# A change to a kernel

A Trainium2 kernel in raw Bass. Each change is traced through the code before it is run; then its result is given, and at the end why.

## The inputs

From the reference program:

~~~python
kernel_name = 'mk_cond_resid_d2_seqx_r4_64bf8c'
~~~

The reference program's inputs, by name, type and shape:

~~~text
x: float32 [16, 256, 512]
cond_2048: float32 [16, 512]
L0_cond_W_emb: float32 [512, 1024]
L0_cond_b_emb: float32 [1024]
L0_cond_g_norm: float32 [512]
L0_cond_W_qkv: float32 [512, 1536]
L0_cond_g_q: float32 [32]
L0_cond_g_k: float32 [32]
L0_cond_W_out: float32 [512, 512]
L1_cond_W_ih: float32 [512, 1536]
L1_cond_W_hh: float32 [512, 1536]
L1_cond_b_ih: float32 [1536]
L1_cond_b_hh: float32 [1536]
~~~

## The kernel

This version passes the check below. Parts that the changes do not touch are left out, as marked.

~~~python
from contextlib import ExitStack
import concourse.bass as bass
from concourse import mybir
F32 = mybir.dt.float32
F32R = mybir.dt.float32r
BF16 = mybir.dt.bfloat16
ALU = mybir.AluOpType
ACT = mybir.ActivationFunctionType
AXX = mybir.AxisListType.X
NB = 16
T = 256
D = 512
NH = 16
DH = 32
KC = 4
# ... lines 16 to 47 stand in the diff
def pieces(t):
    for k in range(START[t], START[t + 1]):
        tt, p = 2 + k // (3 * GP), k % (3 * GP)
        yield tt, p // GP, p % GP, p == 20 and tt + 1 < NT
def nth(b, i, g):
    return 4 * b + 2 * (1 - g) + i
def cond_resid_kernel(nc, x, cond, W_emb, b_emb, g_norm, W_qkv, g_q, g_k, W_out, W_ih, W_hh, b_ih, b_hh, out):
    gscr = nc.dram_tensor("gscr", [NT, 128, 4, 3, 128], F32, kind="Internal").ap()
    xscr = nc.dram_tensor("xscr", [T, NB, D], F32, kind="Internal").ap()
    with ExitStack() as ctx:
        arena = ctx.enter_context(nc.sbuf_tensor("arena", [128, SPACE // 4], F32))
        base = [ADDR]
        def sb(name, shape, dt=F32):
            n = 2 if dt == BF16 else 4
            for k in shape[1:]:
                n *= k
            h = nc.alloc_sbuf_tensor_at(name, shape, dt, offset=base[0])
            base[0] += (n + 31) // 32 * 32
            assert base[0] <= ADDR + SPACE, name
            return h[:]
        ident = sb("ident", [128, 128])
# ... lines 69 to 72 left out
        ssx = sb("ssx", [128, 2])
        msx = sb("msx", [128, 2])
        rx = sb("rx", [128, 2])
        ssq = sb("ssq", [128, 2, NH])
# ... lines 77 to 93 stand in the diff
        xf = sb("xf", [128, 2, T])
        xh = [sb(f"xh{e}", [128, KC, T], F32R) for e in range(2)]
        xl = [sb(f"xl{e}", [128, KC, T], F32R) for e in range(2)]
        a_xb = base[0]
        xb = sb("xb", [128, 2, D])
        raw = sb("raw", [128, 2, D])
        a_wo = base[0]
        wo_h = sb("wo_h", [128, KC, D], F32R)
        a_wl = base[0]
        wo_l = sb("wo_l", [128, KC, D], F32R)
        a_oh = base[0]
        oh = sb("oh", [128, KC, T], F32R)
        ol = sb("ol", [128, KC, T], F32R)
        xres = sb("xres", [128, D])
        x1s = sb("x1s", [128, D])
        xsq = sb("xsq", [128, D])
        a_V = base[0]
        V = sb("V", [128, 2, 2, D])
# ... lines 112 to 120 stand in the diff
        cnat = sb("cnat", [NB, D])
        vnat = sb("vnat", [14, 128])
        condT = sb("condT", [128, KC, 32])
        E2 = sb("E2", [128, 2, NB])
        E = sb("E", [128, NB])
        assert base[0] <= a_qk
        base[0] = a_oh
        bhh = sb("bhh", [128, 3 * D])
        base[0] = a_wl
        wout = sb("wout", [128, KC, D])
        base[0] = a_w
# ... lines 132 to 135 left out
        assert base[0] <= a_wi
        base[0] = a_qk
# ... lines 138 to 140 left out
        assert base[0] <= a_xb
        base[0] = a_wo
        nat1 = sb("nat1", [128, 3, D])
        assert base[0] <= a_wo + 16384
        nat = [nat0, nat1]
        GI = [GI0, GI1]
        base[0] = a_V
        outG = sb("outG", [128, 2, ST, 128])
        assert base[0] <= a_sq
        base[0] = a_P
        v_rz, v_v, v_w, v_n, v_c, v_h = (sb(f"v{k}", [128, 2, 128 if k == 0 else 64]) for k in range(6))
        base[0] = a_sq
        hG = sb("hG", [128, 2, 128])
        hT = sb("hT", [128, 128])
        x1n1 = sb("x1n1", [128, D])
# ... lines 156 to 165 stand in the diff
        whg = whh.rearrange("p c (g n) -> p c g n", g=3)
        def sem(name):
            return ctx.enter_context(nc.semaphore(name))
        s_x, s_xr, s_lcd, s_lc, s_lwe, s_lwo, s_bl = (
            sem(n) for n in ("x", "xres", "cond", "consts", "wemb", "wout", "biases"))
        s_lw = {g: sem(f"wqkv{g}") for g in range(3)}
        s_id, s_cT, s_cTs, s_vn, s_vT, s_cp, s_cd, s_ca, s_ss, s_aff, s_ws, s_wsd, s_woh, s_wi, s_bias = (
            sem(n) for n in ("ident", "cond_turned", "cond_kept", "consts_turned", "consts_kept", "cond_proj", "cond_low", "cond_high", "ss", "aff", "wq_high",
                             "wq_low", "wo_high", "wo_low", "bias_sum"))
        s_ssx, s_rx, s_xs, s_xT, s_xn, s_xh, s_xlo = (
            sem(n) for n in ("x_squares", "x_rsqrt", "x_scaled", "x_turned", "x_affine", "x_high", "x_low"))
        s_qkv, s_sq, s_red, s_rq, s_nrm, s_qT, s_v = (
            sem(n) for n in ("projected", "squared", "reduced", "rsqrt", "normed", "turned", "v_kept"))
        s_S, s_mx, s_ex, s_ri, s_rb, s_P, s_pa, s_pd, s_rT, s_pv, s_o, s_oh, s_ol, s_op = (
            sem(n) for n in ("scores", "maxima", "exps", "recips", "recips_wide", "p_turned", "p_low", "p_high", "recips_turned",
                             "pv", "o", "o_high", "o_low", "out_proj"))
        s_ev = {6: sem("bank6_empty"), 7: sem("bank7_empty")}
# ... lines 183 to 191 left out
        def emptied(eng, piece):
            eng.wait_ge(s_ev[BANK[piece]], EMPTIED[piece])
# ... lines 194 to 197 left out
        def _(sp):
            x_v = xscr.rearrange("(t s) b d -> t (s b) d", s=ST)
            x_j = xscr.rearrange("(t s) b (j f) -> t j b s f", s=ST, j=4)
            def load_x(b):
                if b:
                    sp.wait_ge(s_xT, 2 * b)
                sp.dma_start(xb, x[b].rearrange("(i p) d -> p i d", p=128)).then_inc(s_x, 16)
# ... lines 205 to 247 left out
            sp.dma_start(bias, b_ih.rearrange("(o n) -> o n", o=1).to_broadcast([128, 3 * D])).then_inc(s_bl, 16)
            sp.dma_start(bhh, b_hh.rearrange("(o n) -> o n", o=1).to_broadcast([128, 3 * D])).then_inc(s_bl, 16)
            for b in range(NB):
# ... lines 251 to 263 left out
                if b == NB - 1:
                    sp.wait_ge(s_qkv, 6 * NB)
                    sp.wait_ge(s_bz, 1)
                    for j in range(4):
                        sp.dma_start(BN[32 * j:32 * j + 32, :], b_hh[2 * D + 128 * j:2 * D + 128 * j + 128]
                                     .rearrange("(o n) -> o n", o=1).to_broadcast([32, 128])).then_inc(s_bb, 16)
# ... lines 270 to 326 left out
        def _(pe):
            def bank_free(piece):
                if EMPTIED[piece] > 1:
                    pe.wait_ge(s_ev[BANK[piece]], EMPTIED[piece] - 1)
                else:
                    pe.wait_ge(s_aff, 2)
            def x_transpose(b, half, bank):
                v = ps[:, bank, :].rearrange("p (c t) -> p c t", c=2)
                pe.wait_ge(s_xs, 2 * b + 2)
                for k in range(2):
                    for i in range(2):
                        c = 2 * half + k
                        last = pe.transpose(v[:, k, 128 * i:128 * i + 128], xb[:, i, 128 * c:128 * c + 128], ident)
                last.then_inc(s_xT, 1)
            def project(b, i, g, bank, between=None):
# ... lines 342 to 345 left out
                if b:
                    pe.wait_ge(s_xlo, 2 * b + 2)
                for c in range(KC):
                    if b == 0 and c < 3:
                        pe.wait_ge(s_xlo, 1 if c < 2 else 2)
                        pe.wait_ge(s_wsd, (3, 1 if c == 0 else 2, 4)[g])
                    if c == KC - 1 and between:
                        between()
                    for k, (xp, wp) in enumerate(((xh[e2], wqh), (xl[e2], wqh), (xh[e2], wql))):
                        last = pe.matmul(pB, xp[:, c, m], wp[:, c, n], start=(c == 0 and k == 0), stop=(c == KC - 1 and k == 2))
                last.then_inc(s_qkv, 1)
            def turn(b, i, g, bank):
                r = i
                v = ps[:, bank, :].rearrange("p (c t) -> p c t", c=KC)
                pe.wait_ge(s_nrm, nth(b, i, g) + 1)
# ... lines 361 to 419 stand in the diff
                last.then_inc(s_op, 1)
            def turn_x1(tt, bank):
                v = bank.rearrange("p (c t) -> p c t", c=KC)
                pe.wait_ge(s_xl[tt % 2], 16 * (tt // 2 + 1))
                if tt:
                    pe.wait_ge(s_1c, tt)
                for c in range(KC):
                    last = pe.transpose(v[:, c, :], x1n[tt % 2][:, 128 * c:128 * c + 128], ident)
                last.then_inc(s_1T, 1)
            pe.wait_ge(s_lcd, 16)
            pe.wait_ge(s_id, 2)
            for c in range(KC):
                last = pe.transpose(pM[:, NB * c:NB * c + NB], cnat[:, 128 * c:128 * c + 128], ident[0:NB, 0:NB])
            last.then_inc(s_cT, 1)
            pe.wait_ge(s_cTs, 1)
            pe.wait_ge(s_lwe, 16)
            for h in range(2):
                for c in range(KC):
                    last = pe.matmul(ps[32 * c:32 * c + 32, 4 + h, :], condT[:, c, :], wemb[:, c, D * h:D * h + D],
                                     start=True, stop=True)
                last.then_inc(s_cp, 1)
            pe.wait_ge(s_lc, 160)
            pe.transpose(pM[:, 128:142], vnat, ident[0:14, 0:14]).then_inc(s_vn, 1)
            pe.wait_ge(s_cTs, 3)
            for m in range(2 * KC):
                if m % KC == 0:
                    pe.wait_ge((s_cd, s_ca)[m // KC], 1)
                last = pe.matmul(pss[:, m, :], V[:, 1, m // KC, 128 * (m % KC):128 * (m % KC) + 128], E, start=True, stop=True)
            last.then_inc(s_ss, 1)
# ... lines 449 to 455 left out
            turn(0, 1, 1, 1)
            for half in range(2):
                bank_free(("rows", 1, half))
                x_transpose(1, half, BANK["rows", 1, half])
            def turn_first_q():
                pe.wait_ge(s_qk0[1], 1)
                turn(0, 0, 0, 0)
            project(0, 1, 2, 5, turn_first_q)
            def passed(piece, between=None):
                kind, *a = piece
                bank_free(piece)
                if kind == "project":
                    project(*a, BANK[piece], between and (lambda: passed(between)))
                elif kind == "turn":
                    turn(*a, BANK[piece])
# ... lines 471 to 508 stand in the diff
                    pe.matmul(ps[:, q, 0:192], ident, GI0[:, 0, 0:3, 64 * q:64 * q + 64], start=True, stop=False,
                              skip_group_check=True)
            def gate_piece(tt, g, k):
                G = 3 * tt + g
                half, c = k // KC, k % KC
                n = slice(256 * half, 256 * half + 256)
# ... lines 515 to 520 left out
                for j in range(4):
                    q = slice(32 * j, 32 * j + 32)
                    last = pe.matmul(F[G % 2][q, n], x1T[:, tt % 2, c, q], wih[:, c, g * D + 256 * half:g * D + 256 * half + 256],
                                     start=(c == 0), stop=(c == KC - 1), skip_group_check=True)
# ... lines 525 to 531 stand in the diff
                for g in range(3):
                    for k in range(GP):
                        gate_piece(tt, g, k)
                turn_x1(tt + 1, F[2])
            first_seed()
            for t in range(T):
                for q, c in ((0, 0), (0, 1), (1, 0), (0, 2), (0, 3), (1, 1), (1, 2), (1, 3)):
# ... lines 539 to 544 left out
                    elif (q, c) == (1, 0) and t:
# ... lines 546 to 548 left out
                    for j in range(4):
                        last = pe.matmul(ps[32 * j:32 * j + 32, q, 0:192], hT[:, 32 * c:32 * c + 32],
                                         whg[:, c, :, 128 * j + 64 * q:128 * j + 64 * q + 64],
                                         start=False, stop=(c == KC - 1), skip_group_check=True)
                    if c == KC - 1:
                        last.then_inc(s_sum[q], 1)
# ... lines 555 to 559 left out
        def _(v):
            def x_scale(b):
                v.wait_ge(s_rx, 2 * b + 2)
                for i in range(2):
                    v.tensor_scalar(xb[:, i, :], xb[:, i, :], rx[:, i:i + 1], None, ALU.mult).then_inc(s_xs, 1)
            def affine(b, half, bank):
                r = ps[:, bank, :].rearrange("p (c t) -> p c t", c=2)
                xo = xf1 if b < 2 and half else xf
                v.wait_ge(s_xT, 2 * b + half + 1)
                if b == 0 and half == 0:
                    v.wait_ge(s_aff, 5)
                if b:
                    v.wait_ge(s_xlo, 2 * b + half if b > 1 else half + 1)
                for k in range(2):
                    c = 2 * half + k
                    done = v.tensor_scalar(xo[:, k, :], r[:, k, :], Aff[:, c, b:b + 1], Shf[:, c, b:b + 1], ALU.mult, ALU.add)
                done.then_inc(*((s_ev[bank], 1) if b else (s_xn, 1)))
            def squares(b, i, g):
                k = nth(b, i, g)
                v.wait_ge(s_sq, k + 1)
                if k >= 2:
                    v.wait_ge(s_rq, 2 * (k - 1))
                v.tensor_reduce(ssq[:, i, :], sq[:, i, :].rearrange("p (h d) -> p h d", d=DH), AXX, ALU.add).then_inc(s_red, 1)
            def normalize(b, i, g):
                k = nth(b, i, g)
                rv = raw[:, i, :].rearrange("p (h d) -> p h d", d=DH)
                src = rv if k > 2 else ps[:, 2 + k, :].rearrange("p (h d) -> p h d", d=DH)
                if k == 2:
                    v.wait_ge(s_qT, 1)
                v.wait_ge(s_rq, 2 * k + 2)
                v.tensor_tensor(rv, src, rq[:, i, :].unsqueeze(2).to_broadcast([128, NH, DH]), ALU.mult).then_inc(s_nrm, 1)
            def keep_turned_k(i):
                v.wait_ge(s_qT, i + 1)
                v.tensor_copy(kT[0][:, i, :, :], ps[:, i, :].rearrange("p (c t) -> p c t", c=KC)).then_inc(s_qk0[1], 1)
            def wq_low(k, g, c0, c1):
                n = slice(g * D, (g + 1) * D)
# ... lines 596 to 621 stand in the diff
                if i:
                    v.wait_ge(s_xo[0], 16 * (b + 1))
                elif b:
                    v.wait_ge(s_xo[1], 16 * b)
                v.tensor_tensor(x1s, ps[:, BANK["out", b, i], :], xres, ALU.add).then_inc(s_ev[BANK["out", b, i]], 1)
            def keep_gate(tt, g, bank):
# ... lines 628 to 631 left out
                elif tt >= 2 and g == 0:
                    v.wait_ge(s_st[e2], 48 * (tt // 2))
                v.tensor_tensor(nat[e2][:, g, :], bank, bias[:, g * D:(g + 1) * D], ALU.add).then_inc(s_gb, 1)
# ... lines 635 to 637 left out
            v.tensor_tensor(E2, ident[:, 0:64].rearrange("p (a b) -> p a b", b=32)[:, :, 0:NB],
                            ident[:, 64:128].rearrange("p (a b) -> p a b", b=32)[:, :, 0:NB], ALU.add).then_inc(s_cTs, 1)
# ... lines 640 to 642 left out
            v.tensor_copy(V[:, 1, 0, :], ps[:, 4, :]).then_inc(s_cd, 1)
# ... lines 644 to 649 left out
            v.tensor_tensor(Aff, pss[:, 0:KC, :], vT[:, 0:KC].unsqueeze(2).to_broadcast([128, KC, NB]), ALU.add).then_inc(s_aff, 1)
            v.tensor_tensor(Shf, pss[:, KC:2 * KC, :], vT[:, KC:2 * KC].unsqueeze(2).to_broadcast([128, KC, NB]),
                            ALU.add).then_inc(s_aff, 1)
            v.tensor_scalar(gqs, vT[:, 12:13], float(DH) ** -0.5, None, ALU.mult).then_inc(s_aff, 1)
            v.wait_ge(s_aff, 3)
            v.tensor_tensor(gqs, gqs, vT[:, 13:14], ALU.mult).then_inc(s_aff, 1)
            v.wait_ge(s_aff, 1)
            v.scalar_tensor_tensor(out=Aff, in0=Aff, scalar=1.0, in1=vT[:, 8:12].unsqueeze(2).to_broadcast([128, KC, NB]),
                                   op0=ALU.add, op1=ALU.mult).then_inc(s_aff, 1)
            affine(0, 0, 0)
            affine(0, 1, 1)
            wq_low(0, 1, 1, KC)
            wq_low(1, 0, 0, KC)
            squares(0, 0, 1)
            wq_low(2, 2, 0, KC)
            squares(0, 1, 1)
            normalize(0, 0, 1)
            keep_turned_k(0)
            squares(0, 0, 0)
            normalize(0, 1, 1)
            x_scale(1)
            keep_turned_k(1)
# ... lines 672 to 738 stand in the diff
            for tt in range(2):
                for g in range(3):
                    keep_gate(tt, g, F[(3 * tt + g) % 2])
            for t in range(T):
                gi = GI[t // ST % 2][:, t % ST, 3, :]
                h_old, h_new = hG[:, (t + 1) % 2, :], hG[:, t % 2, :]
                f = [slice(0, 64), slice(64, 128)]
                def r_times_n(q):
                    v.wait_ge(s_tr, 2 * t + q + 1)
                    v.scalar_tensor_tensor(out=v_v[:, q, :], in0=v_rz[:, q, 0:64], scalar=1.0, in1=ps[:, q, 0:64],
                                           op0=ALU.add, op1=ALU.mult).then_inc(s_u, 1)
                def before_n(q):
                    v.wait_ge(s_u, 2 * t + q + 1)
                    v.scalar_tensor_tensor(out=v_w[:, q, :], in0=v_v[:, q, :], scalar=0.5, in1=gi[:, f[q]],
                                           op0=ALU.mult, op1=ALU.add).then_inc(s_w, 1)
# ... lines 754 to 756 left out
                def new_part(q):
                    v.wait_ge(s_n, 2 * t + q + 1)
                    v.tensor_tensor(v_n[:, q, :], v_n[:, q, :], v_c[:, q, :], ALU.mult).then_inc(s_d, 1)
                def new_h(q):
                    v.wait_ge(s_d, 2 * t + q + 1)
                    v.scalar_tensor_tensor(out=h_new[:, f[q]], in0=v_h[:, q, :], scalar=0.5, in1=v_n[:, q, :],
                                           op0=ALU.mult, op1=ALU.add).then_inc(s_h, 1)
# ... lines 764 to 780 left out
                turn_h(1)
                for pt, g, k, turned in pieces(t):
                    if k == GP - 1:
# ... lines 784 to 797 stand in the diff
                    emptied(s, ("rows", b, half))
                    if b > 1:
                        s.wait_ge(s_qkv, 6 * (b - 1))
                else:
                    s.wait_ge(s_xn, half + 1)
                s.copy(xh[b % 2][:, h, :], xf1 if b < 2 and half else xf).then_inc(s_xh, 1)
            def keep_raw(b, i, g):
                k = nth(b, i, g)
                bank = BANK["project", b, i, g]
                s.wait_ge(s_qkv, 6 * b + k - 4 * b + 1 if b else 6)
                s.wait_ge(s_qT, k - 1)
                s.copy(raw[:, i, :], ps[:, bank, :]).then_inc(s_ev[bank], 1)
            def square_raw(b, i, g):
                k = nth(b, i, g)
                emptied(s, ("project", b, i, g))
                s.wait_ge(s_red, k - 1)
                s.activation(sq[:, i, :], raw[:, i, :], ACT.Square).then_inc(s_sq, 1)
            def keep_turned(b, i, g):
                bank = BANK["turn", b, i, g]
# ... lines 817 to 823 stand in the diff
                    s.copy(kT[b % 2][:, i, :, :], r).then_inc(s_ev[bank], 1)
            def keep_v(b, i):
# ... lines 826 to 844 stand in the diff
                    s.wait_ge(s_g, 3 * (tt - 1))
                s.copy(x1T[:, tt % 2, :, :], bank.rearrange("p (c t) -> p c t", c=KC)).then_inc(s_1c, 1)
            def wq_high(g):
                n = slice(g * D, (g + 1) * D)
                s.wait_ge(s_lw[g], 16)
                s.copy(wqh[:, :, n], wstage[:, :, n]).then_inc(s_ws, 1)
            def square_first(k):
                s.wait_ge(s_qkv, k + 1)
# ... lines 853 to 859 stand in the diff
            x_high(0, 0)
# ... lines 861 to 867 stand in the diff
            s.copy(wo_h, wout).then_inc(s_woh, 1)
            square_first(2)
            keep_v(0, 0)
            x_high(1, 0)
            s.wait_ge(s_qT, 3)
            s.activation(qT[0][:, 0, :, :], ps[:, 0, :].rearrange("p (c t) -> p c t", c=KC), ACT.Copy,
# ... lines 874 to 915 stand in the diff
            for t in range(T):
                def gates(q):
                    s.wait_ge(s_sum[q], t + 1)
                    s.activation(v_rz[:, q, :], ps[:, q, 64:192], ACT.Tanh, scale=0.5).then_inc(s_tr, 1)
                def one_less_z(q):
                    s.wait_ge(s_tr, 2 * t + q + 1)
                    s.activation(v_c[:, q, :], v_rz[:, q, 64:128], ACT.Copy, bias=0.5, scale=-0.5)
# ... lines 923 to 925 left out
                def seed(q):
                    if t == T - 1:
# ... lines 928 to 945 left out
        def _(g_):
            def rsqrt_x(b):
                g_.wait_ge(s_ssx, 2 * b + 2)
                g_.tensor_scalar(msx, ssx, 1.0 / D, EPS, ALU.mult, ALU.add).then_inc(s_rx, 1)
                g_.wait_ge(s_rx, 2 * b + 1)
                if b:
                    g_.wait_ge(s_xs, 2 * b)
                else:
                    g_.wait_ge(s_id, 4)
                g_.tensor_tensor(rx, msx, mh[:, 0:2], ALU.pow).then_inc(s_rx, 1)
            def x_low(b, half):
                h = slice(2 * half, 2 * half + 2)
                g_.wait_ge(s_xh, 2 * b + half + 1)
                g_.tensor_tensor(xl[b % 2][:, h, :], xf1 if b < 2 and half else xf, xh[b % 2][:, h, :].bitcast(F32), ALU.subtract).then_inc(s_xlo, 1)
            def rsqrt(b, i, g):
                k = nth(b, i, g)
                g_.wait_ge(s_red, k + 1)
                g_.tensor_scalar(msq[:, i, :], ssq[:, i, :], 1.0 / DH, EPS, ALU.mult, ALU.add).then_inc(s_rq, 1)
                g_.wait_ge(s_rq, 2 * k + 1)
                if k >= 2:
                    g_.wait_ge(s_nrm, k - 1)
                g_.tensor_tensor(rq[:, i, :], msq[:, i, :], mh, ALU.pow).then_inc(s_rq, 1)
            def clear(e2, k, n):
                g = GI[e2][:, k:k + n]
                g_.memset(g[:, :, 1:5, :], 0.0).then_inc(s_bz, 1)
                g_.tensor_copy(g[:, :, 0, :], BN.unsqueeze(1).to_broadcast([128, n, 128])).then_inc(s_bz, 1)
            g_.memset(ident, 0.0).then_inc(s_id, 1)
            g_.wait_ge(s_id, 1)
            g_.affine_select(out=ident, in_=ident, compare_op=ALU.not_equal, fill=1.0, base=0, pattern=[[-1, 128]],
                             channel_multiplier=1).then_inc(s_id, 1)
            g_.memset(condT, 0.0).then_inc(s_id, 1)
            g_.memset(mh, -0.5).then_inc(s_id, 1)
# ... lines 978 to 980 left out
            g_.wait_ge(s_lwo, 16)
            for c in range(KC):
                w = wout[:, c, 128 * c:128 * c + 128]
                g_.tensor_tensor(w, w, ident, ALU.add).then_inc(s_wi, 1)
            rsqrt_x(1)
            rsqrt(0, 0, 1)
            rsqrt(0, 1, 1)
            rsqrt(0, 0, 0)
            x_low(1, 0)
            x_low(1, 1)
            rsqrt(0, 1, 0)
            g_.wait_ge(s_woh, 1)
            for c in range(KC):
                g_.tensor_tensor(wo_l[:, c, :], wout[:, c, :], wo_h[:, c, :].bitcast(F32), ALU.subtract).then_inc(s_wi, 1)
            for b in range(NB - 1):
# ... lines 996 to 1004 stand in the diff
                    x_low(m, 1)
            g_.wait_ge(s_red, 4 * NB)
            g_.memset(hG, 0.0).then_inc(s_bz, 1)
            g_.wait_ge(s_qkv, 6 * NB)
# ... lines 1009 to 1015 stand in the diff
                tt, k = t // ST, t % ST
                g_.wait_ge(s_h, 2 * t + 2)
                if k == 0:
                    loaded(g_, tt)
                    if tt >= 2:
                        g_.wait_ge(s_out[tt % 2], 64 * (tt // 2))
                g_.tensor_tensor(outG[:, tt % 2, k, :], hG[:, t % 2, :], GI[tt % 2][:, k, 4, :],
# ... lines 1023 to 1044 left out
~~~

## The check

Each version is built for the chip and then run in the instruction-level simulator with its race detector on. The run must end, and the outputs must be finite and agree with the reference within bounds. A version can fail by a data race, a semaphore race, a deadlock, NaN or inf, wrong values, a read of memory that it has not written, or a refusal by the build. The simulator fills memory that was never written with NaN and refuses most reads of bytes that still belong to an earlier tile.

## Change 1, to the kernel above

~~~diff
--- before.py
+++ after.py
@@ -16,32 +16,31 @@
 ST = 8
 NT = T // ST
 NU = NB * 8
+NP = NU // 2
 EPS = 1e-6
 ADDR = 16512
 SPACE = 212832
 PASS = [("rows", 1, 0), ("rows", 1, 1), ("project", 0, 1, 0)]
-for _U in range(8 * NB):
-    _b, _u = _U // 8, _U % 8
-    _n, _m = _b + 1, _b + 2
-    PASS += [("recips", _U)]
-    if _n < NB:
-        PASS += {0: [("project", _n, 0, 1)], 1: [("project", _n, 1, 1)], 3: [("project", _n, 0, 0), ("turn", _n, 0, 1)],
-                 4: [("project", _n, 1, 0), ("turn", _n, 1, 1)], 5: [("project", _n, 0, 2)],
-                 6: [("project", _n, 1, 2), ("turn", _n, 0, 0)], 7: [("out", _b, 0)]}.get(_u, [])
-    elif _u == 5:
-        PASS += [("out", _b, 0)]
-    if _u == (0 if _b else 1):
-        PASS += [("turn", _b, 1, 0)]
-    if _b and _u == 2:
-        PASS += [("out", _b - 1, 1)]
-    if _m < NB and _u in (5, 6):
-        PASS += [("rows", _m, _u - 5)]
+def slots(p):
+    b, v = p // 4, p % 4
+    n, m = b + 1, b + 2
+    if n == NB:
+        return [(None, None, None), ((None, ("out", b - 1, 1), ("out", b, 0), None)[v], None, None)]
+    rows = ("rows", m, v - 2) if m < NB and v > 1 else None
+    return [
+        [(("project", n, 0, 1), None, None), (("project", n, 1, 1), None if b else ("turn", 0, 1, 0), None)],
+        [(("project", n, 0, 0), ("turn", n, 0, 1), None), (("out", b - 1, 1) if b else None, ("turn", n, 1, 1), None)],
+        [(("project", n, 1, 0), ("turn", n, 0, 0), None), (("project", n, 0, 2), None, rows)],
+        [(("project", n, 1, 2), None, rows), (("out", b, 0), ("turn", n, 1, 0), None)],
+    ][v]
+for _p in range(NP):
+    PASS += [("recips", _p)] + [_x for _slot in slots(_p) for _x in _slot if _x]
 BANK = {p: 6 if p[0] in ("project", "out") or p == ("rows", 1, 1) else 7 for p in PASS}
 EMPTIED = {}
 for _p in PASS:
     EMPTIED[_p] = sum(BANK[_p] == BANK[_o] for _o in EMPTIED) + 1
 BANK["out", NB - 1, 1] = 7
-EMPTIED["out", NB - 1, 1] = EMPTIED["recips", 8 * NB - 1] + 1
+EMPTIED["out", NB - 1, 1] = EMPTIED["recips", NP - 1] + 1
 GP = 2 * KC
 PIECES = 3 * GP * (NT - 2)
 START = [min(3 * _t, PIECES) for _t in range(T + 1)]
@@ -77,17 +76,18 @@
         msq = sb("msq", [128, 2, NH])
         rq = sb("rq", [128, 2, NH])
         mh = sb("mh", [128, NH])
-        nmx = sb("nmx", [128, 2, 4])
-        rsum = sb("rsum", [128, 2, 4])
-        rinv = sb("rinv", [128, 2, 4])
-        rB = sb("rB", [128, 128])
-        rTs = sb("rTs", [128, 2, 128])
+        nmx = sb("nmx", [128, 4, 4])
+        rsum = sb("rsum", [128, 4, 4])
+        rinv = sb("rinv", [128, 8])
+        rB = sb("rB", [128, 2, 128])
+        rTs = sb("rTs", [128, 2, 256])
         bias = sb("bias", [128, 3 * D])
         a_w = base[0]
         wqh = sb("wqh", [128, KC, 3 * D], F32R)
         wql = sb("wql", [128, KC, 3 * D], F32R)
         a_wi = base[0]
-        base[0] += 4 * KC * 3 * D
+        P = sb("P", [128, 4, 4, T])
+        base[0] = a_wi + 4 * KC * 3 * D
         wih = sb("wih", [128, KC, 3 * D])
         a_qk = base[0]
         qT, kT = ([sb(f"{n}T{e}", [128, 2, KC, 128]) for e in range(2)] for n in "qk")
@@ -112,9 +112,8 @@
         a_sq = base[0]
         sq = sb("sq", [128, 2, D])
         a_P = base[0]
-        P = sb("P", [128, 2, 4, T])
-        PT = sb("PT", [128, 4, 2, 128])
-        xf1 = PT[:, 2:4, :, :].rearrange("p j k t -> p j (k t)")
+        PT = sb("PT", [128, 2, 4, 2, 128])
+        xf1 = sb("xf1", [128, 2, T])
         base[0] = a_wi
         wemb = sb("wemb", [128, KC, 2 * D])
         wstage = sb("wstage", [128, KC, 3 * D])
@@ -156,10 +155,9 @@
         x1n = [x1n0, x1n1]
         assert base[0] <= a_P
         ps = ctx.enter_context(nc.psum_tensor("ps", [128, 8, 512], F32))
-        pS = [ps[:, k, 0:T] for k in range(4)]
-        pS2 = [ps[:, 0:2, 0:T], ps[:, 2:4, 0:T]]
+        pS = [ps[:, 0:4, T * e:T * e + T] for e in range(2)]
         pP = ps[:, 4:6, :].rearrange("p a (j k t) -> p (a j) k t", j=2, k=2)
-        pO, pR = ps[:, 5, 0:128], ps[:, 7, 0:128]
+        pO, pR = ps[:, 5, 0:256], ps[:, 7, 0:256]
         pM = ps[:, 7, :]
         F = [ps[:, 6, :], ps[:, 2, :], ps[:, 3, :]]
         pss = ps[:, 6, 0:2 * KC * NB].rearrange("p (m b) -> p m b", b=NB)
@@ -361,59 +359,71 @@
                 for c in range(KC):
                     last = pe.transpose(v[:, c, :], raw[:, r, 128 * c:128 * c + 128], ident)
                 last.then_inc(s_qT, 1)
-            def scores(U):
-                b, c, i = U // 8, U % 4, U % 8 // 4
-                if U == 0:
+            def scores(p):
+                b, i, c = p // 4, p % 4 // 2, 2 * (p % 2)
+                if p == 0:
                     pe.wait_ge(s_qk0[1], 2)
                     pe.wait_ge(s_qk0[0], 1)
                     pe.wait_ge(s_v, 1)
-                elif U % 8 == 0:
+                elif p % 4 == 0:
                     emptied(pe, ("turn", b, 1, 1))
                     emptied(pe, ("turn", b, 0, 0))
-                elif U % 8 == 4:
+                elif p % 4 == 2:
                     emptied(pe, ("turn", b, 1, 0))
-                if U:
-                    pe.wait_ge(s_ex, 2 * U)
-                for j in range(4):
-                    q = slice(32 * j, 32 * j + 32)
-                    last = pe.matmul(pS[j], qT[b % 2][q, i, c, :], kT[b % 2][q, :, c, :], start=True, stop=True)
+                if p:
+                    pe.wait_ge(s_ex, 2 * p)
+                for e in range(2):
+                    for j in range(4):
+                        q = slice(32 * j, 32 * j + 32)
+                        last = pe.matmul(pS[e][:, j, :], qT[b % 2][q, i, c + e, :], kT[b % 2][q, :, c + e, :],
+                                         start=True, stop=True)
                 last.then_inc(s_S, 1)
             def turn_p(U):
-                if U == NU - 1:
-                    pe.wait_ge(s_ex, 2 * NU)
+                p, e = U // 2, U % 2
+                if U == NU - 2:
+                    pe.wait_ge(s_ex, NU)
                 elif U == 0:
                     pe.wait_ge(s_v, 2)
                 for j in range(4):
-                    if j == 2 and U:
-                        pe.wait_ge(s_o, U)
+                    if e and j == 0:
+                        pe.wait_ge(s_pa, U)
+                    elif e and j == 2:
+                        pe.wait_ge(s_pd, U)
+                    elif p and j == 2:
+                        pe.wait_ge(s_o, p)
                     for k in range(2):
-                        last = pe.transpose(pP[:, j, k, :], P[:, U % 2, j, 128 * k:128 * k + 128], ident)
+                        last = pe.transpose(pP[:, j, k, :], P[:, U % 4, j, 128 * k:128 * k + 128], ident)
                     if j % 2:
                         last.then_inc(s_P, 1)
-            def times_v(U):
-                b, c = U // 8, U % 4
-                pe.wait_ge(s_pa, U + 1)
-                pe.wait_ge(s_pd, U + 1)
-                if U % 8 == 0 and b:
+            def times_v(p):
+                b, c = p // 4, 2 * (p % 2)
+                pe.wait_ge(s_pa, 2 * p + 2)
+                pe.wait_ge(s_pd, 2 * p + 2)
+                if p % 4 == 0 and b:
                     emptied(pe, ("project", b, 0, 2))
                     emptied(pe, ("project", b, 1, 2))
-                for k in range(2):
-                    for j in range(4):
-                        h = 4 * c + j
-                        last = pe.matmul(pO[32 * j:32 * j + 32, :], V[:, b % 2, k, 32 * h:32 * h + 32], PT[:, j, k, :],
-                                         start=(k == 0), stop=(k == 1))
+                for e in range(2):
+                    for k in range(2):
+                        for j in range(4):
+                            h = 4 * (c + e) + j
+                            last = pe.matmul(pO[32 * j:32 * j + 32, 128 * e:128 * e + 128], V[:, b % 2, k, 32 * h:32 * h + 32],
+                                             PT[:, e, j, k, :], start=(k == 0), stop=(k == 1))
                 last.then_inc(s_pv, 1)
-            def turn_recips(U):
-                bank_free(("recips", U))
-                pe.wait_ge(s_rb, U + 1)
-                pe.transpose(pR, rB, ident).then_inc(s_rT, 1)
-            def out_proj(b, i):
+            def turn_recips(p):
+                bank_free(("recips", p))
+                pe.wait_ge(s_rb, p + 1)
+                for e in range(2):
+                    last = pe.transpose(pR[:, 128 * e:128 * e + 128], rB[:, e, :], ident)
+                last.then_inc(s_rT, 1)
+            def out_proj(b, i, between=None):
                 bank = BANK["out", b, i]
                 m = slice(128 * i, 128 * i + 128)
-                pe.wait_ge(s_ol, 8 * b + 4 * i + 4)
+                pe.wait_ge(s_ol, 4 * b + 2 * i + 2)
                 if (b, i) == (0, 0):
                     pe.wait_ge(s_wi, 2 * KC)
                 for c in range(KC):
+                    if c == KC - 1 and between:
+                        between()
                     for k, (op, wp) in enumerate(((oh, wo_h), (ol, wo_h), (oh, wo_l))):
                         last = pe.matmul(ps[:, bank, :], op[:, c, m], wp[:, c, :], start=(c == 0 and k == 0),
                                          stop=(c == KC - 1 and k == 2))
@@ -471,38 +481,24 @@
                 elif kind == "rows":
                     x_transpose(*a, BANK[piece])
                 else:
-                    out_proj(*a)
+                    out_proj(*a, between and (lambda: passed(between)))
             scores(0)
             passed(("project", 0, 1, 0))
-            for U in range(NU):
-                b, u = U // 8, U % 8
-                n, m = b + 1, b + 2
-                if U + 1 < NU:
-                    scores(U + 1)
-                turn_p(U)
-                turn_recips(U)
-                if u == 2 and b:
-                    passed(("out", b - 1, 1))
-                elif u == 5 and n == NB or u == 7 and n < NB:
-                    passed(("out", b, 0))
-                if n < NB:
-                    if u == 0:
-                        passed(("project", n, 0, 1), ("turn", b, 1, 0) if b else None)
-                    elif u == 1:
-                        passed(("project", n, 1, 1), None if b else ("turn", 0, 1, 0))
-                    elif u == 3:
-                        passed(("project", n, 0, 0), ("turn", n, 0, 1))
-                    elif u == 4:
-                        passed(("project", n, 1, 0), ("turn", n, 1, 1))
-                    elif u == 5:
-                        passed(("project", n, 0, 2))
-                    elif u == 6:
-                        passed(("project", n, 1, 2), ("turn", n, 0, 0))
-                    if u in (5, 6) and m < NB:
-                        passed(("rows", m, u - 5))
-                elif u == 0:
-                    passed(("turn", b, 1, 0))
-                times_v(U)
+            for p in range(NP):
+                if p + 1 < NP:
+                    scores(p + 1)
+                turn_p(2 * p)
+                turn_recips(p)
+                for e, (piece, within, behind) in enumerate(slots(p)):
+                    if e:
+                        turn_p(2 * p + 1)
+                    if piece:
+                        passed(piece, within)
+                    elif within:
+                        passed(within)
+                    if behind:
+                        passed(behind)
+                times_v(p)
             def first_seed():
                 loaded(pe, 0)
                 for q in range(2):
@@ -525,7 +521,7 @@
                 if k == GP - 1:
                     last.then_inc(s_g, 1)
             emptied(pe, ("out", NB - 1, 0))
-            emptied(pe, ("recips", NU - 1))
+            emptied(pe, ("recips", NP - 1))
             turn_x1(0, F[2])
             passed(("out", NB - 1, 1))
             for tt in range(2):
@@ -596,26 +592,31 @@
                 v.wait_ge(s_ws, k + 1)
                 v.tensor_tensor(wql[:, c0:c1, n], wstage[:, c0:c1, n], wqh[:, c0:c1, n].bitcast(F32),
                                 ALU.subtract).then_inc(s_wsd, 1)
-            def maxima(U, h):
-                v.wait_ge(s_S, U + 1)
-                v.tensor_reduce(nmx[:, U % 2, 2 * h:2 * h + 2], pS2[h], AXX, ALU.max, negate=True).then_inc(s_mx, 1)
-            def scale(U):
-                emptied(v, ("recips", U))
-                v.wait_ge(s_pv, U + 1)
-                v.tensor_tensor(rTs[:, U % 2, :], pO, rTs[:, U % 2, :], ALU.mult).then_inc(s_o, 1)
-            def high(U):
-                b, c, i = U // 8, U % 4, U % 8 // 4
-                v.wait_ge(s_o, U + 1)
-                if U == 0:
+            def maxima(U):
+                v.wait_ge(s_S, U // 2 + 1)
+                v.tensor_reduce(nmx[:, U % 4, :], pS[U % 2], AXX, ALU.max, negate=True).then_inc(s_mx, 1)
+            def keep_turned_p(U):
+                v.wait_ge(s_P, 2 * U + 2)
+                v.tensor_copy(PT[:, U % 2, 2:4, :, :], pP[:, 2:4, :, :]).then_inc(s_pd, 1)
+            def scale(p):
+                emptied(v, ("recips", p))
+                v.wait_ge(s_pv, p + 1)
+                v.tensor_tensor(rTs[:, p % 2, :], pO, rTs[:, p % 2, :], ALU.mult).then_inc(s_o, 1)
+            def high(p):
+                b, i, c = p // 4, p % 4 // 2, 2 * (p % 2)
+                v.wait_ge(s_o, p + 1)
+                if p == 0:
                     v.wait_ge(s_bias, 1)
                 if b and c == 0:
                     v.wait_ge(s_op, 2 * (b - 1) + i + 1)
-                v.tensor_copy(oh[:, c, 128 * i:128 * i + 128], rTs[:, U % 2, :]).then_inc(s_oh, 1)
-            def low(U):
-                c, i = U % 4, U % 8 // 4
+                v.tensor_copy(oh[:, c:c + 2, 128 * i:128 * i + 128],
+                              rTs[:, p % 2, :].rearrange("p (c t) -> p c t", c=2)).then_inc(s_oh, 1)
+            def low(p):
+                i, c = p % 4 // 2, 2 * (p % 2)
                 q = slice(128 * i, 128 * i + 128)
-                v.wait_ge(s_oh, U + 1)
-                v.tensor_tensor(ol[:, c, q], rTs[:, U % 2, :], oh[:, c, q].bitcast(F32), ALU.subtract).then_inc(s_ol, 1)
+                v.wait_ge(s_oh, p + 1)
+                v.tensor_tensor(ol[:, c:c + 2, q], rTs[:, p % 2, :].rearrange("p (c t) -> p c t", c=2),
+                                oh[:, c:c + 2, q].bitcast(F32), ALU.subtract).then_inc(s_ol, 1)
             def out_sum(b, i):
                 v.wait_ge(s_op, 2 * b + i + 1)
                 v.wait_ge(s_xr, 16 * (2 * b + i + 1))
@@ -672,67 +673,71 @@
             affine(1, 0, BANK["rows", 1, 0])
             normalize(0, 0, 0)
             affine(1, 1, BANK["rows", 1, 1])
-            def recips(U):
-                v.wait_ge(s_ex, 2 * U + 2)
-                v.reciprocal(rinv[:, U % 2, :], rsum[:, U % 2, :]).then_inc(s_ri, 1)
-                if U:
-                    v.wait_ge(s_rT, U)
-                v.wait_ge(s_ri, U + 1)
-                v.tensor_copy(rB.rearrange("p (j d) -> p j d", j=4),
-                              rinv[:, U % 2, :].unsqueeze(2).to_broadcast([128, 4, DH])).then_inc(s_rb, 1)
-            maxima(0, 0)
-            maxima(0, 1)
+            def recips(p):
+                v.wait_ge(s_ex, 2 * p + 2)
+                v.reciprocal(rinv.rearrange("p (e j) -> p e j", e=2), rsum[:, 2 * (p % 2):2 * (p % 2) + 2, :]).then_inc(s_ri, 1)
+                if p:
+                    v.wait_ge(s_rT, p)
+                v.wait_ge(s_ri, p + 1)
+                v.tensor_copy(rB.rearrange("p e (j d) -> p (e j) d", j=4),
+                              rinv.unsqueeze(2).to_broadcast([128, 8, DH])).then_inc(s_rb, 1)
+            maxima(0)
+            maxima(1)
             recips(0)
-            for U in range(NU):
-                b, u = U // 8, U % 8
+            for p in range(NP):
+                b, w = p // 4, p % 4
                 n, m = b + 1, b + 2
-                if U:
-                    scale(U - 1)
-                if U + 1 < NU:
-                    maxima(U + 1, 0)
-                    maxima(U + 1, 1)
-                v.wait_ge(s_P, 2 * U + 2)
-                if U == 0:
-                    v.wait_ge(s_xlo, 4)
-                v.tensor_copy(PT[:, 2:4, :, :], pP[:, 2:4, :, :]).then_inc(s_pd, 1)
-                if U:
-                    high(U - 1)
-                    low(U - 1)
-                if U == 0:
+                if p:
+                    scale(p - 1)
+                if w == 1 and n < NB:
+                    squares(n, 1, 1)
+                if p + 1 < NP:
+                    maxima(2 * p + 2)
+                keep_turned_p(2 * p)
+                if p == 0:
                     squares(0, 1, 0)
-                elif U == 1:
+                if n < NB:
+                    if w == 1:
+                        normalize(n, 0, 1)
+                    elif w == 2:
+                        normalize(n, 0, 0)
+                    elif w == 3:
+                        normalize(n, 1, 0)
+                if p + 1 < NP:
+                    maxima(2 * p + 3)
+                if w == 1 and n < NB:
+                    normalize(n, 1, 1)
+                if p:
+                    high(p - 1)
+                    low(p - 1)
+                if w == 2 and m < NB:
+                    x_scale(m)
+                keep_turned_p(2 * p + 1)
+                if p == 0:
                     normalize(0, 1, 0)
                 if n < NB:
-                    if u == 1:
+                    if w == 0:
                         squares(n, 0, 1)
-                    elif u == 2:
-                        squares(n, 1, 1)
-                        normalize(n, 0, 1)
-                    elif u == 3:
-                        normalize(n, 1, 1)
-                    elif u == 4:
+                    elif w == 1:
                         squares(n, 0, 0)
-                        if m < NB:
-                            x_scale(m)
-                    elif u == 5:
+                    elif w == 2:
                         squares(n, 1, 0)
-                        normalize(n, 0, 0)
-                    elif u == 6:
-                        normalize(n, 1, 0)
-                if U + 1 < NU:
-                    recips(U + 1)
-                if U == 0:
+                if w == 3 and m < NB:
+                    affine(m, 1, BANK["rows", m, 1])
+                if p + 1 < NP:
+                    recips(p + 1)
+                if p == 0:
                     v.wait_ge(s_bl, 32)
                     v.tensor_tensor(bias[:, 0:2 * D], bias[:, 0:2 * D], bhh[:, 0:2 * D], ALU.add).then_inc(s_bias, 1)
-                if b and u == 2:
+                if b and w == 1:
                     out_sum(b - 1, 1)
-                elif u == 5 and n == NB or u == 7 and n < NB:
+                elif w == 2 and n == NB or w == 3 and n < NB:
                     out_sum(b, 0)
-                if m < NB and u in (5, 6):
-                    affine(m, u - 5, BANK["rows", m, u - 5])
-            scale(NU - 1)
-            high(NU - 1)
-            low(NU - 1)
+                if w == 2 and m < NB:
+                    affine(m, 0, BANK["rows", m, 0])
+            scale(NP - 1)
+            high(NP - 1)
+            low(NP - 1)
             v.wait_ge(s_b0, 64)
             v.transpose(hT, hG[:, 1, :]).then_inc(s_hc, 1)
             out_sum(NB - 1, 1)
@@ -784,14 +789,13 @@
                         keep_gate(pt, g, F[(3 * pt + g) % 2])
         @block.scalar
         def _(s):
-            def square(b):
+            def square(b, i):
                 s.wait_ge(s_x, 16 * (b + 1))
-                if b:
+                if b and i == 0:
                     s.wait_ge(s_rx, 2 * b)
-                for i in range(2):
-                    if b or i:
-                        s.wait_ge(s_ssx, 2 * b + i)
-                    s.activation(xsq, xb[:, i, :], ACT.Square, accum_out=ssx[:, i:i + 1]).then_inc(s_ssx, 1)
+                if b or i:
+                    s.wait_ge(s_ssx, 2 * b + i)
+                s.activation(xsq, xb[:, i, :], ACT.Square, accum_out=ssx[:, i:i + 1]).then_inc(s_ssx, 1)
             def x_high(b, half):
                 h = slice(2 * half, 2 * half + 2)
                 if b:
@@ -817,7 +821,7 @@
                 r = ps[:, bank, :].rearrange("p (c t) -> p c t", c=KC)
                 s.wait_ge(s_qT, nth(b, i, g) + 1)
                 if b >= 2 and i == 0:
-                    s.wait_ge(s_S, 8 * (b - 1))
+                    s.wait_ge(s_S, 4 * (b - 1))
                 if g == 0:
                     s.activation(qT[b % 2][:, i, :, :], r, ACT.Copy, scale=gqs).then_inc(s_ev[bank], 1)
                 else:
@@ -826,19 +830,24 @@
                 bank = BANK["project", b, i, 2] if b else (2, 5)[i]
                 s.wait_ge(s_qkv, 6 * b + 5 + i if b else 4 + i)
                 if b >= 2 and i == 0:
-                    s.wait_ge(s_pv, 8 * (b - 1))
+                    s.wait_ge(s_pv, 4 * (b - 1))
                 s.copy(V[:, b % 2, i, :], ps[:, bank, :]).then_inc(s_ev[bank] if b else s_v, 1)
-            def exps(U, h):
-                s.wait_ge(s_mx, 2 * U + h + 1)
-                for j in (2 * h, 2 * h + 1):
-                    last = s.activation(P[:, U % 2, j, :], pS[j], ACT.Exp, bias=nmx[:, U % 2, j:j + 1],
-                                        accum_out=rsum[:, U % 2, j:j + 1])
+            def exps(U):
+                s.wait_ge(s_mx, U + 1)
+                for j in range(4):
+                    last = s.activation(P[:, U % 4, j, :], pS[U % 2][:, j, :], ACT.Exp, bias=nmx[:, U % 4, j:j + 1],
+                                        accum_out=rsum[:, U % 4, j:j + 1])
                 last.then_inc(s_ex, 1)
-            def keep_recips(U):
-                s.wait_ge(s_rT, U + 1)
+            def keep_recips(p):
+                s.wait_ge(s_rT, p + 1)
+                if p >= 2:
+                    s.wait_ge(s_ol, p - 1)
+                s.copy(rTs[:, p % 2, :], pR).then_inc(s_ev[7], 1)
+            def keep_turned_p(U):
+                s.wait_ge(s_P, 2 * U + 1)
                 if U >= 2:
-                    s.wait_ge(s_ol, U - 1)
-                s.copy(rTs[:, U % 2, :], pR).then_inc(s_ev[7], 1)
+                    s.wait_ge(s_pv, U // 2)
+                s.copy(PT[:, U % 2, 0:2, :, :], pP[:, 0:2, :, :]).then_inc(s_pa, 1)
             def x1_keep(tt, bank):
                 s.wait_ge(s_1T, tt + 1)
                 if tt >= 2:
@@ -853,7 +862,8 @@
                 if k == 2:
                     s.wait_ge(s_red, 1)
                 s.activation(sq[:, k % 2, :], ps[:, 2 + k, :], ACT.Square).then_inc(s_sq, 1)
-            square(0)
+            square(0, 0)
+            square(0, 1)
             s.wait_ge(s_cp, 2)
             s.copy(V[:, 1, 1, :], ps[:, 5, :]).then_inc(s_ca, 1)
             wq_high(1)
@@ -861,7 +871,8 @@
             x_high(0, 1)
             wq_high(0)
             wq_high(2)
-            square(1)
+            square(1, 0)
+            square(1, 1)
             square_first(0)
             square_first(1)
             s.wait_ge(s_wi, KC)
@@ -874,42 +885,52 @@
                          scale=gqs).then_inc(s_qk0[0], 1)
             keep_v(0, 1)
             x_high(1, 1)
-            exps(0, 0)
-            exps(0, 1)
+            exps(0)
+            exps(1)
             keep_raw(0, 1, 0)
             square_raw(0, 1, 0)
-            for U in range(NU):
-                b, u = U // 8, U % 8
+            for p in range(NP):
+                b, w = p // 4, p % 4
                 n, m = b + 1, b + 2
-                if u == 6 and m < NB:
+                if w == 3 and m < NB:
                     x_high(m, 0)
-                s.wait_ge(s_P, 2 * U + 1)
-                if U:
-                    s.wait_ge(s_pv, U)
-                s.copy(PT[:, 0:2, :, :], pP[:, 0:2, :, :]).then_inc(s_pa, 1)
-                if U + 1 < NU:
-                    exps(U + 1, 0)
-                keep_recips(U)
-                if U + 1 < NU:
-                    exps(U + 1, 1)
-                if u == (0 if b else 1):
-                    keep_turned(b, 1, 0)
+                keep_turned_p(2 * p)
+                keep_recips(p)
+                if p + 1 < NP:
+                    exps(2 * p + 2)
                 if n < NB:
-                    if u in (0, 1):
-                        keep_raw(n, u, 1)
-                        square_raw(n, u, 1)
-                    elif u == 2 and m < NB:
-                        square(m)
-                    elif u in (3, 4):
-                        keep_turned(n, u - 3, 1)
-                        keep_raw(n, u - 3, 0)
-                        square_raw(n, u - 3, 0)
-                    elif u == 5:
+                    if w == 0:
+                        keep_raw(n, 0, 1)
+                        square_raw(n, 0, 1)
+                    elif w == 1:
+                        keep_turned(n, 0, 1)
+                        keep_raw(n, 0, 0)
+                        square_raw(n, 0, 0)
+                    elif w == 2:
+                        keep_turned(n, 0, 0)
+                        keep_raw(n, 1, 0)
+                        square_raw(n, 1, 0)
+                    else:
+                        keep_v(n, 1)
+                keep_turned_p(2 * p + 1)
+                if p + 1 < NP:
+                    exps(2 * p + 3)
+                if n < NB:
+                    if w == 0:
+                        if b == 0:
+                            keep_turned(0, 1, 0)
+                        keep_raw(n, 1, 1)
+                        square_raw(n, 1, 1)
+                    elif w == 1:
+                        keep_turned(n, 1, 1)
+                    elif w == 2:
                         keep_v(n, 0)
-                    elif u == 6:
-                        keep_turned(n, 0, 0)
-                        keep_v(n, 1)
-                    if u == 7 and m < NB:
+                    else:
+                        keep_turned(n, 1, 0)
+                if m < NB:
+                    if w < 2:
+                        square(m, w)
+                    elif w == 3:
                         x_high(m, 1)
             for tt in range(3):
                 x1_keep(tt, F[2])
@@ -996,9 +1017,9 @@
                 n, m = b + 1, b + 2
                 rsqrt(n, 0, 1)
                 rsqrt(n, 1, 1)
+                rsqrt(n, 0, 0)
                 if m < NB:
                     rsqrt_x(m)
-                rsqrt(n, 0, 0)
                 rsqrt(n, 1, 0)
                 if m < NB:
                     x_low(m, 0)
@@ -1009,7 +1030,7 @@
             g_.wait_ge(s_bb, 64)
             for k in range(4):
                 clear(0, 2 * k, 2)
-            g_.wait_ge(s_S, NU)
+            g_.wait_ge(s_S, NP)
             for k in range(4):
                 clear(1, 2 * k, 2)
             for t in range(T):
~~~

### Trace

1. The hunks in order.
 - `slots(p)`/`PASS`: order of pieces on banks 6 and 7, now per pair; `NP = 64`.
 - Buffers: `nmx`, `rsum` get 4 slots; `rinv` is one [128, 8]; `rB`, `rTs` double; `P` has 4 slots and moves to `a_wi`.
 - `PT` has 2 slots; `xf1` gets its own bytes.
 - PSUM views: `pS[e]` is banks 0-3, columns 256e onward; `pO`, `pR` are 256 wide.
 - PE: `scores`, `times_v`, `turn_recips` per pair, `turn_p` per unit; `out_proj` takes `between`; new main loop.
 - Vector: `maxima(U)`, `keep_turned_p`, pairwise `scale`, `high`, `low`, `recips`; new loop.
 - Scalar: `square(b, i)`, `exps(U)`, `keep_turned_p`; thresholds 8 become 4; new loop.
 - Pool: `rsqrt(n, 0, 0)` moves before `rsqrt_x(m)`; the `s_S` wait becomes `NP`.

2. Space. `P` takes 4·4·256·4 = 16384 bytes of the 24576-byte hole, then `base[0] = a_wi + 4 * KC * 3 * D` restores the old address. Small buffers grow by 32+32+512+1024 = 1600 bytes. At `a_P`, the old 8192+4096 become 8192+2048, which is 2048 less. The total falls by 448 bytes.

3. Who else owns the hole? `wemb` is 4·1024·4 = 16384 bytes at `a_wi`, exactly under `P`; `wstage` begins after it. PE reads `wemb` before the `s_cp` increments, and Scalar has `s.wait_ge(s_cp, 2)` before `exps(0)`. Ordered. Placements in lines 132-140 are bounded by asserts to other regions. SP's left-out waits are not visible.

4. Does the PASS order match PE's issue order? For p=0: recips 0, project(1,0,1), project(1,1,1), turn(0,1,0). PE calls `turn_recips(p)` and then walks the same `slots(p)`, with `within` after the piece's `bank_free`. p=5: project(2,0,0), turn(2,0,1), out(0,1), turn(2,1,1), same order. p=60..63: only out(14,1) at 61 and out(15,0) at 62. The last bank-7 piece is recips 63, matching `EMPTIED["recips", NP - 1] + 1`.

5. Counts. Projections come as 01, 11, 00, 10, 02, 12, which matches `6 * b + k - 4 * b + 1` and `6 * b + 5 + i`. Turns come as 01, 11, 00, 10, which matches `nth`. `out_proj` waits `4*b + 2*i + 2`: out(0,0) needs 2, given by `low(1)` at DVE p=2; PE reaches it at p=3. out(15,1) needs 64, given by `low(63)`.

6. P, nmx, rsum reuse. `exps(2p+2)` overwrites P slot of unit 2p-2. Scalar has already passed `s_P >= 4p+1`, after PE's transposes of 2p-2. `rsum` of that slot was read by `recips(p-1)`, and `keep_recips(p)` waits `s_rT` p+1, which follows it. `maxima(2p+2)` waits `s_S` p+2, which follows PE's `s_ex` wait of 2p+2. All are closed.

7. Single `rinv`: can `reciprocal` of p+1 overtake the copy of p? It waits `s_ex` 2p+4. Those exps follow `keep_recips(p)` on Scalar, which waits `s_rT` p+1, hence `s_rb` p+1, the copy's own completion. Closed by semaphores rather than queue order. `rB` rewriting is held by `v.wait_ge(s_rT, p)`.

8. PT and pP. Unit 2p writes PT slot 0, last read by `times_v(p-1)`. Scalar waits `s_pv` U//2 = p; Vector's `scale(p-1)` waits `s_pv` p. For U odd PE waits `s_pa >= U` before bank 4 and `s_pd >= U` before bank 5. For U even, bank 4 was released by the `s_pa` wait of `times_v(p-1)`, and bank 5 by `s_o >= p`. The removed `s_xlo` wait guarded `xf1` inside PT; `xf1` no longer lies there.

9. First trip. PE: scores(0), project(0,1,0), scores(1) waiting `s_ex` 2, turn_p(0), recips 0, project(1,0,1). That needs bank 6 emptied by `keep_raw(0, 1, 0)`, which Scalar issues before its loop. Next turn_p(1) and project(1,1,1) with turn(0,1,0), needing `s_nrm` 4. Vector issues `normalize(0, 1, 0)` after `keep_turned_p(1)`, whose `s_P` 4 PE has already given. No cycle.

10. Middle trip, b=1, p=4..7. 
 - p=5: turn(2,0,1) needs `normalize(2,0,1)`, issued after `keep_turned_p(10)`; turn_p(10) precedes it on PE. out(0,1) needs bank 6 from `keep_raw(2,0,0)`, issued before Scalar's odd unit. turn(2,1,1) needs `normalize(2,1,1)`, before Vector's odd `keep_turned_p`.
 - p=6: `x_scale(3)` needs `rsqrt_x(3)`, behind `rsqrt(2,0,0)` on Pool, whose squares ended p=5; Scalar's two `square(3, w)` are at p=4 and 5. rows(3,0) follows on PE.
 - p=7: `affine(3,1)` needs `x_low(3,0)`, from `x_high(3,0)` at the head of Scalar's p=7. turn(2,1,0) then needs that affine's bank-7 release, which Vector issues before `recips(8)`. `x_high(3,1)` is at Scalar's end. No cycle.

11. Last trip. U=126 waits `s_ex` 128, covering both units of pair 63. After the loop Vector does scale, high and low of 63, then out_sum. `oh` reuse: `high(6)` waits `s_op` 2, given at PE p=5. Closed.

12. Operands. `pS[e][:, j, :]` keeps each row tile j in its own bank, so different row tiles never share one. In `times_v` the e=0 group finishes before e=1's `start` clears bits in bank 5. The reciprocal is [128,2,4] on both sides; `rB` merges e and j cleanly.

13. Shared banks 0-3. `exps(0)` on Scalar needs only `s_mx` 1 and reads columns 0:256 of banks 0-3. `maxima(1)` on Vector reads columns 256:512 of the same banks, and nothing orders the two. The old halves kept them in different banks. The Trainium skill (PSUM page) says that ScalarE and VectorE reads of one bank and quadrant collide on the chip, even at disjoint columns. These are reads only, of disjoint bytes, so no data order is broken. Whether the simulator's detector counts read against read is not shown.

14. GRU overlay: `v_rz` and its neighbours take 3584 bytes at `a_P`, over PT, which `times_v(63)` read earlier in PE order before any `s_sum`. Pool's `s_S >= 64` is reachable with 64 score pairs. Fine.

15. Weighing. Counts, slots and bank queues all close. The riskiest new byte access is P over `wemb`, closed by `s.wait_ge(s_cp, 2)`. The one open matter is the read-read overlap on banks 0-3; were it counted, it would be met first, at `exps(0)`. The forecast is a pass, with a bank conflict as the main alternative.

Verdict before the run: it passes the check (chance of passing: 69 in 100).

### Result

The version failed with a data race.

~~~text
PsumBankConflict: PSUM bank conflict (core 0): Activation READ(ps) and the earlier DVE READ(ps) both use PSUM bank 0, partitions 0-31, and nothing orders them: the earlier instruction is DVE instruction #36 and engine Activation is only synchronized with DVE instructions through #35.
Prior Instruction I-20009 : DVE TensorReduce wait:S[scores]>=1 out=[dt.float32@nmx_61_set+4:[[16, 128], [1, 4]]] in=[dt.float32@ps_set+256:[[4096, 128], [512, 4], [1, 256]]] op=AluOpType.max axis=AxisListType.X negate=True  update:S[maxima]++1
Current Instruction I-28057 : ACT Activation wait:S[maxima]>=1 out=[dt.float32@P_69_set:[[4096, 128], [1, 256]], dt.float32@rsum_62_set:[[16, 128], [1, 1]]] in=[dt.float32@ps_set:[[4096, 128], [1, 256]], dt.float32@nmx_61_set:[[16, 128], [1, 1]], 1, 0] func=ActivationFunctionType.Exp 
~~~

## Trying a fix

Step 13: DVE #36 is `maxima(1)` at `ps_set+256`, the Activation is `exps(0)`; its `S[maxima]>=1` covers only #35, `maxima(0)`. `exps` must wait for both maxima of its pair; splitting units by bank would put different row tiles into one bank.

~~~diff
--- before.py
+++ after.py
@@ -834,5 +834,5 @@
                 s.copy(V[:, b % 2, i, :], ps[:, bank, :]).then_inc(s_ev[bank] if b else s_v, 1)
             def exps(U):
-                s.wait_ge(s_mx, U + 1)
+                s.wait_ge(s_mx, U // 2 * 2 + 2)
                 for j in range(4):
                     last = s.activation(P[:, U % 4, j, :], pS[U % 2][:, j, :], ACT.Exp, bias=nmx[:, U % 4, j:j + 1],
~~~

Both maxima of a pair now finish before either of its exps starts, and the next pair's maxima already follow `s_ex` through `scores`. The new risk is a cycle: `exps(2p+2)` now waits for `maxima(2p+3)`. What precedes it on Vector needs Scalar only up to the previous trip, plus PE's `turn_p(2p)`, so none is found. No bytes or totals move. A fault elsewhere that the early stop hid remains the main doubt. Chance of passing: 81 in 100.

The patched version passed the check.

The run confirms that the conflict on banks 0 to 3 is gone and that the longer wait closes no cycle; it was not run on a chip. The patch cures the fault and gives up the overlap of a pair's first exps with its second maxima. "`exps` must wait for both maxima of its pair" is too strong: reducing both units over banks 0 and 1, then 2 and 3, with the exps split and released the same way, would also keep the two engines on different banks.

## Why change 1 failed

The Trainium skill (PSUM page) decides it: ScalarE and VectorE accesses to one bank and quadrant need an order, reads against reads at disjoint columns included. Before the change, `pS2 = [ps[:, 0:2, 0:T], ps[:, 2:4, 0:T]]` kept the half being reduced in other banks than the half being exponentiated. On a chip, reads that overlap raise error 1004 and mostly return wrong data.

The trace in hindsight. Step 13 found the exact pair: "`exps(0)` on Scalar needs only `s_mx` 1 ... and nothing orders the two." It then played this down with "These are reads only, of disjoint bytes, so no data order is broken". The PSUM page, cited in that very step, reports wrong data for such reads, so for the chip nothing was left to settle. Whether the detector counts them was indeed not shown before the run; the result reports the conflict as a data race.

Step 15 then ranked an overlap already shown to be unordered below a pass. Its remark that "bank queues all close" fits the queues of banks 6 and 7 that steps 4, 9 and 10 traced, and says nothing of banks 0 to 3.

The patched version passed, so the check found no second fault behind this one. The space sums in step 2 recount correctly.

To carry over. When a change packs two work units into different columns of the same PSUM banks, check every pair of accesses by two different engines among TensorE, ScalarE and VectorE by bank and quadrant, reads against reads included. A semaphore count that releases one engine after the first unit leaves the second unit's read unordered unless another wait orders it.
